# Gated sign-weight FFN, three-tap convolution, block attention and a second FFN

A Trainium2 kernel in Tile, and a series of changes to it. Each change is traced through the code, then its result is given.

Rows of `x` are held in 128-row tiles; the first `Ffn` normalises each row, routes it, scales it, multiplies it by the sign weights `sw`, and adds half the result and half the bias in place. The half bias lies in `hbias`, which is loaded once, scaled in place by ScalarE, and added to a row by the accumulating DMA in `add_bias`; the second `Ffn` uses the same tile. `begin` is built under `tc.manual_schedule()`, so its first rows keep the order of the code, with small steps hung between matmuls through `beside` tables; `run` then handles the other rows. The normalised rows pass through a six-output Winograd convolution, attention inside blocks of 128, a projection, and the second `Ffn`. Tile generates the semaphore waits for data from recorded reads and writes, and pools such as `xring`, `xnp` and `work1` bound how many tiles of a tag live at once.

## The inputs

The reference program's inputs, by name, type and shape:

~~~text
L0_attn_inputs: float32 [1, 2048, 1024]
L0_attn_conv_w: float32 [3, 1024, 768]
L0_attn_conv_b: float32 [768]
L0_attn_wq: float32 [256, 16, 64]
L0_attn_bq: float32 [16, 64]
L0_attn_wk: float32 [256, 16, 64]
L0_attn_bk: float32 [16, 64]
L0_attn_wv: float32 [256, 16, 64]
L0_attn_bv: float32 [16, 64]
L0_attn_wo: float32 [16, 64, 256]
L0_attn_bo: float32 [256]
L0_attn_proj_w: float32 [256, 1024]
L0_attn_proj_b: float32 [1024]
L0_ffn_weight: float32 [1024, 1024]
L0_ffn_bias: float32 [1024]
L0_ffn_gate_w: float32 [8, 1024]
L0_ffn_in_channel_scale: float32 [8, 1024]
L0_ffn_out_channel_scale: float32 [8, 1024]
~~~

## The kernel

This version passes the check below.

~~~python
from contextlib import ExitStack
import concourse.bass as bass
import concourse.tile as tile
from concourse import mybir
from concourse.bass import ds, ts
from concourse.masks import make_identity
from concourse._compat import with_exitstack
F32 = mybir.dt.float32
F32R = mybir.dt.float32r
DRAM = bass.MemoryType.DRAM
AF = mybir.ActivationFunctionType
ALU = mybir.AluOpType
AX = mybir.AxisListType
PSUM = bass.MemoryType.PSUM
P = 128
NB = 512
EPS = 1e-5
NEG_INF = -1.0e9
@with_exitstack
def kernel_body(
    ctx: ExitStack,
    tc: tile.TileContext,
    x: bass.AP,
    conv_w: bass.AP,
    conv_b: bass.AP,
    wq: bass.AP,
    bq: bass.AP,
    wk: bass.AP,
    bk: bass.AP,
    wv: bass.AP,
    bv: bass.AP,
    wo: bass.AP,
    bo: bass.AP,
    proj_w: bass.AP,
    proj_b: bass.AP,
    weight_t: bass.AP,
    bias: bass.AP,
    gate_t: bass.AP,
    ics: bass.AP,
    ocs: bass.AP,
    out: bass.AP,
):
    nc = tc.nc
    T, D = x.shape
    E = ics.shape[0]
    W, HE = wq.shape
    DH = 64
    NT = T // P
    DC = D // P
    NW = conv_w.shape[0]
    WC = W // P
    NHP = HE // P
    NG = T // NB
    BPG = NB // P
    NH2 = D // NB
    QC = 32
    QSCALE = 1.0 / (DH**0.5)
    def pool(stack, name, bufs, **kw):
        return stack.enter_context(tc.tile_pool(name=name, bufs=bufs, reuse_waits="tile", **kw))
    const = pool(ctx, "const", 1)
    spill = pool(ctx, "spill", 1, space=DRAM)
    small = pool(ctx, "small", 4)
    banks = {n: pool(ctx, f"ps_{n}", 2, space=PSUM) for n in ("mm", "acc", "tr", "sm")}
    def bank(kind, shape, name):
        return banks[kind].tile(shape, F32, name=name, tag=kind)
    fw = pool(ctx, "fw", 1)
    tables = fw.tile([P, NB], F32R, name="tables")
    assert NH2 == 2 and 16 * E == P
    hbias = fw.tile([P, D], F32, name="hbias")
    b1 = ctx.enter_context(ExitStack())
    cwp = pool(b1, "cwp", 6)
    ve = pool(b1, "ve", 1)
    wins = b1.enter_context(ExitStack())
    xwp = pool(wins, "xwp", 2, side="right")
    ring = b1.enter_context(ExitStack())
    sw = pool(ring, "sw1", 1, side="right").tile([P, DC, D], F32R, name="sw")
    xring = pool(ring, "xring", 8, side="right")
    xnp = pool(ring, "xnp", 3, side="right")
    x1 = {}
    def load_x(t):
        x1[t] = xring.tile([P, D], F32, name=f"x1_{t}", tag="x1")
        nc.sync.dma_start(out=x1[t], in_=x[ts(t, P), :])
    def pin(ins):
        tc.keep_in_program_order(ins)
    ident = const.tile([P, P], F32, name="ident")
    make_identity(nc, ident)
    nhalf = const.tile([P, 1], F32, name="nhalf")
    nc.gpsimd.memset(nhalf, -0.5)
    gate_sb = const.tile([P, DC, QC], F32, name="gate_sb")
    nc.gpsimd.memset(gate_sb, 0.0)
    fold = const.tile([P, E], F32, name="fold")
    lower = const.tile([P, 1], F32, name="lower")
    sides = const.tile([P, 1], F32, name="sides")
    def small_constants():
        nc.vector.tensor_copy(fold, ident[:, 0:E])
        for j in range(1, 4):
            nc.vector.tensor_tensor(fold, fold, ident[:, ds(j * QC, E)], ALU.add)
        half = ident.rearrange("p (g h j) -> p g h j", g=4, h=2)[:, :, 1, :]
        nc.vector.tensor_reduce(lower, half, AX.XY, ALU.add)
        nc.vector.tensor_scalar(sides, lower, -2.0, 1.0, ALU.mult, ALU.add)
    def table_loads(raw):
        for n, src in enumerate((ics, ocs)):
            for h in range(NH2):
                nc.gpsimd.dma_start(
                    out=raw[ts(2 * n + h, QC), :],
                    in_=src[:, ts(h, NB)].unsqueeze(0).broadcast_to([4, E, NB]),
                )
    def upper_terms(raw, upper, n):
        nc.scalar.copy(upper[ts(n, P // 2), :], raw[ts(n, P // 2), :])
    def lower_terms(raw, n):
        at = ts(n, P // 2)
        nc.vector.tensor_scalar(raw[at, :], raw[at, :], lower[at, :], None, ALU.mult)
    def table_terms(raw, upper, n):
        at = ts(n, P // 2)
        nc.vector.scalar_tensor_tensor(
            tables[at, :], upper[at, :].bitcast(F32), sides[at, :], raw[at, :], ALU.mult, ALU.add
        )
    conv_b_sb = const.tile([P, NW], F32, name="conv_b_sb")
    bq_sb = const.tile([P, NHP], F32, name="bq_sb")
    bk_sb = const.tile([P, NHP], F32, name="bk_sb")
    bv_sb = const.tile([P, NHP], F32, name="bv_sb")
    bo_sb = const.tile([P, WC], F32, name="bo_sb")
    def normalize(dst, src, name, pinned=False, on_vector=False):
        sums_of(dst, src, name, pinned, on_vector)()
    def sums_of(dst, src, name, pinned=False, on_vector=False):
        stats = small.tile([P, NH2, 6], F32, name=f"st_{name}", tag="stats")
        for h in range(NH2):
            ins = nc.vector.bn_stats(out=stats[:, h, :], in_=src[:, ts(h, NB)])
            if pinned:
                pin(ins)
        mv = small.tile([P, 2], F32, name=f"mv_{name}", tag="mv")
        nc.vector.bn_aggr(out=mv, in_=stats)
        rstd = small.tile([P, 1], F32, name=f"rs_{name}", tag="rstd")
        nc.vector.tensor_scalar(rstd, mv[:, 1:2], EPS, None, ALU.add)
        nc.gpsimd.tensor_tensor(rstd, rstd, nhalf, ALU.pow)
        if on_vector:
            def by_vector():
                for h in range(on_vector):
                    cols = ts(h, D // on_vector)
                    nc.vector.tensor_scalar(dst[:, cols], src[:, cols], mv[:, 0:1], rstd, ALU.subtract, ALU.mult)
            return by_vector
        shift = small.tile([P, 1], F32, name=f"sh_{name}", tag="shift")
        nc.gpsimd.tensor_scalar(shift, mv[:, 0:1], rstd, -1.0, ALU.mult, ALU.mult)
        return lambda: nc.scalar.activation(dst, src, AF.Identity, bias=shift, scale=rstd)
    class Ffn:
        def __init__(self, name, sw, work, xnp, first, end, row, ahead, after, between, beside, kept=1, leave=None):
            self.behind = False
            self.kept, self.leave = kept, leave or (lambda t, h: None)
            self.name, self.sw, self.work, self.xnp, self.first, self.end = name, sw, work, xnp, first, end
            self.row, self.ahead, self.after, self.between, self.beside = row, ahead, after, between, beside
            self.xns, self.xnTs, self.lgps, self.routs, self.rTs, self.oscs, self.ys = ({} for _ in range(7))
        def norm(self, t, pinned=False, on_vector=False):
            for n in range(t, min(t + 2, self.end)):
                self.ahead(n)
            self.norm_sums(t, pinned, on_vector)()
        def norm_sums(self, t, pinned=False, on_vector=False):
            self.xns[t] = self.xnp.tile([P, D], F32, name=f"xn_{self.name}_{t}", tag="xn")
            return sums_of(self.xns[t], self.row(t), f"{self.name}_{t}", pinned, on_vector)
        def add_bias(self, t):
            nc.gpsimd.dma_start(out=self.row(t), in_=hbias, accum_op=ALU.add)
        def transpose(self, t, copies=(nc.scalar.copy, nc.scalar.copy)):
            xn = self.xns.pop(t)
            xnT = self.work.tile([P, DC, P], F32, name=f"xnT_{self.name}_{t}", tag="xnT", bufs=3)
            for h, copy in enumerate(copies):
                tr = bank("tr", [P, 4, P], f"tr_{self.name}_{t}_{h}")
                for c in range(4):
                    nc.tensor.transpose(tr[:, c, :], xn[:, ts(4 * h + c, P)], ident)
                copy(xnT[:, 4 * h : 4 * h + 4, :], tr)
            self.xnTs[t] = xnT
        def gate(self, t):
            xnT = self.xnTs[t]
            lgp = bank("sm", [P, P], f"lgp_{self.name}_{t}")
            for c in range(DC):
                nc.tensor.matmul(
                    lgp[ts(c % 4, QC), :],
                    lhsT=gate_sb[:, c, :],
                    rhs=xnT[:, c, :],
                    start=(c < 4),
                    stop=(c >= DC - 4),
                )
            lgs = small.tile([P, P], F32, name=f"lgs_{self.name}_{t}", tag="lgs", bufs=2)
            nc.scalar.copy(lgs, lgp)
            self.lgps[t] = lgs
        def route(self, t, beside=lambda: None):
            lg = bank("sm", [P, E], f"lg_{self.name}_{t}")
            nc.tensor.matmul(lg, lhsT=self.lgps.pop(t), rhs=fold, start=True, stop=True)
            nmax = small.tile([P, 1], F32, name=f"nm_{self.name}_{t}", tag="nmax")
            nc.vector.tensor_reduce(nmax, lg, AX.X, ALU.max, negate=True)
            rout = small.tile([P, E], F32, name=f"ro_{self.name}_{t}", tag="rout")
            rsum = small.tile([P, 1], F32, name=f"rsum_{self.name}_{t}", tag="rsum")
            nc.scalar.activation(rout, lg, AF.Exp, bias=nmax, accum_out=rsum)
            beside()
            nc.vector.reciprocal(rsum, rsum)
            rhl = small.tile([P, 8, 2, E], F32R, name=f"rhl_{self.name}_{t}", tag="rhl")
            copies = rout.unsqueeze(1).broadcast_to([P, 8, E])
            nc.vector.tensor_scalar(rhl[:, :, 0, :], copies, rsum, None, ALU.mult)
            nc.vector.scalar_tensor_tensor(
                rhl[:, :, 1, :], copies, rsum, rhl[:, :, 0, :].bitcast(F32), ALU.mult, ALU.subtract
            )
            self.routs[t] = rhl
        def turn(self, t):
            rt = bank("sm", [P, P], f"rt_{self.name}_{t}")
            nc.tensor.transpose(rt, self.routs.pop(t).bitcast(F32).rearrange("p a b e -> p (a b e)"), ident)
            rT = small.tile([P, P], F32R, name=f"rT_{self.name}_{t}", tag="rT", bufs=2)
            nc.vector.tensor_copy(rT, rt)
            self.rTs[t] = rT
        def scale(self, t, copy=nc.scalar.copy, out=False, lows=(nc.gpsimd, nc.gpsimd)):
            xnT, rT = self.xnTs.pop(t), self.rTs[t]
            yhl = self.work.tile([P, 2, DC, P], F32R, name=f"y_{self.name}_{t}", tag="y")
            scs = [bank("tr", [P, 4, P], f"is_{self.name}_{t}_{h}") for h in range(NH2)]
            for c in range(4):
                for h, sc in enumerate(scs):
                    nc.tensor.matmul(
                        sc[:, c, :],
                        lhsT=tables[ts(h, QC), ts(c, P)],
                        rhs=rT[ts(h, QC), :],
                        start=True,
                        stop=True,
                    )
            if out:
                self.out_scale(t)
            for h, sc in enumerate(scs):
                y = xnT[:, 4 * h : 4 * h + 4, :]
                nc.vector.tensor_tensor(y, y, sc, ALU.mult)
                yh, yl = (yhl[:, n, 4 * h : 4 * h + 4, :] for n in range(2))
                copy(yh, y)
                lows[h].tensor_tensor(yl, y, yh.bitcast(F32), ALU.subtract)
            self.ys[t] = yhl
        def out_scale(self, t):
            rT = self.rTs.pop(t)
            osc = self.work.tile([P, D], F32, name=f"os_{self.name}_{t}", tag="osc")
            pos = [bank("acc", [P, NB], f"po_{self.name}_{t}_{h}") for h in range(NH2)]
            for h, po in enumerate(pos):
                rows = ts(NH2 + h, QC)
                nc.tensor.matmul(po, lhsT=rT[rows, :], rhs=tables[rows, :], start=True, stop=True)
            for h, po in enumerate(pos):
                nc.scalar.mul(osc[:, ts(h, NB)], po, 0.5)
            self.oscs[t] = osc
        def main(self, t, *halves, beside={}, apart=DC):
            y, xrow = self.ys[t], self.row(t)
            pms = {h: bank("mm", [P, NB], f"pm_{self.name}_{t}_{h}") for h in halves}
            for c, h in [(c, h) for c in range(apart) for h in halves] + [
                (c, h) for h in halves for c in range(apart, DC)
            ]:
                if h == halves[0] and c in beside:
                    beside[c]()
                for n in range(2):
                    ins = nc.tensor.matmul(
                        pms[h],
                        lhsT=y[:, n, c, :],
                        rhs=self.sw[:, c, ts(h, NB)],
                        start=(c == 0 and n == 0),
                        stop=(c == DC - 1 and n == 1),
                    )
                    if self.behind:
                        pin(ins)
                        self.behind = False
                if c == DC - 1:
                    o, xt = self.oscs[t][:, ts(h, NB)], xrow[:, ts(h, NB)]
                    nc.vector.tensor_tensor(pms[h], pms[h], o, ALU.mult)
                    nc.vector.tensor_tensor(xt, xt, pms[h], ALU.add)
                    self.leave(t, h)
            if NH2 - 1 in pms:
                del self.ys[t], self.oscs[t]
        def fill(self):
            a = self.first
            return [
                lambda: [(self.norm(t, t > a), self.add_bias(t)) for t in range(a, a + 3)],
                lambda: self.on(self.transpose, a),
                lambda: self.on(self.gate, a),
                lambda: (self.on(self.route, a), self.on(self.transpose, a + 1)),
                lambda: (self.on(self.turn, a), self.on(self.gate, a + 1)),
                lambda: self.scale(a, out=True),
                lambda: (self.on(self.route, a + 1), self.on(self.transpose, a + 2)),
                lambda: (self.on(self.turn, a + 1), self.norm(a + 3, True), self.add_bias(a + 3)),
            ]
        def on(self, stage, t, *more):
            if self.first <= t < self.end:
                stage(t, *more)
        def run(self, first):
            self.behind = first > self.first
            for t in range(first, self.end):
                if t + 2 not in self.lgps:
                    self.on(self.gate, t + 2)
                if t + 1 < self.end:
                    self.scale(t + 1, out=True)
                self.main(t, 0, beside={DC // 2: lambda: self.on(self.route, t + 2)})
                self.on(self.transpose, t + 3)
                self.on(self.between, t - 2)
                self.on(self.norm, t + 4, t < self.kept)
                self.on(self.add_bias, t + 4)
                self.main(t, 1, beside={DC // 2: lambda: self.on(self.turn, t + 2)})
                self.on(self.after, t - 1)
                self.beside(t)
    NK = 8
    SCALES = (1.0, -2.0 / 9, -2.0 / 9, 1.0 / 90, 1.0 / 90, 1.0 / 180, 1.0 / 180, 1.0)
    PAIRS = ((1, 2), (3, 4), (5, 6))
    QT = 3 * P // 6
    NQ = -(-T // 6)
    TRIPLES = -(-NT // 3)
    SIZES = [min(QT, NQ - n * QT) for n in range(TRIPLES)]
    ROW = QT + 1
    LEFT, RIGHT = 5 * ROW - 1, QT
    AT = (LEFT, *(j * ROW for j in range(6)), 1)
    KEPT = (TRIPLES - 2, TRIPLES - 1)
    win_dram = [spill.tile([P, DC, 6 * ROW], F32, name=f"win_{n}") for n in range(KEPT[0])]
    x2, x2ns, xws = {}, {}, {}
    V = {k: ve.tile([P, DC, NQ], F32, name=f"v_{k}", tag=f"v{k}") for k in (0, NK - 1)}
    def next_x(t):
        if t not in x1:
            load_x(t)
    def window(n):
        if n not in xws:
            xws[n] = xwp.tile([P, DC, 6 * ROW], F32, name=f"xw_{n}", tag="xw")
            if SIZES[n] < QT:
                rows6 = xws[n].rearrange("p c (k q) -> p c k q", q=ROW)
                nc.gpsimd.memset(rows6[:, :, :, SIZES[n] - 1 :], 0.0)
            else:
                nc.gpsimd.memset(xws[n][:, :, 2 * ROW - 1 :: ROW], 0.0)
            if n == 0:
                nc.gpsimd.memset(xws[n][:, :, LEFT : LEFT + 1], 0.0)
        return xws[n]
    def norm_x2(t):
        x2_sums(t)()
    def x2_sums(t):
        xn = x2ns[t] = xnp.tile([P, D], F32, name=f"x2n_{t}", tag="xn")
        x2[t] = spill.tile([P, D], F32, name=f"x2_{t}")
        nc.sync.dma_start(out=x2[t], in_=x1[t])
        return sums_of(xn, x1.pop(t), f"x2_{t}", on_vector=2 * (t + 1 == NT))
    def transpose_x2(t):
        xn = x2ns.pop(t)
        n, third = divmod(t, 3)
        xw = window(n)
        at = third * P
        head = -at % 6
        tail = (at + P) % 6
        for h in range(DC // 4):
            tr = bank("acc", [P, 4, P], f"tr2_{t}_{h}")
            for c in range(4):
                nc.tensor.transpose(tr[:, c, :], xn[:, ts(4 * h + c, P)], ident)
            rows6 = xw[:, 4 * h : 4 * h + 4, :].rearrange("p c (k q) -> p c k q", q=ROW)
            q, whole = (at + head) // 6, (P - head - tail) // 6
            copy = nc.scalar.copy
            copy(
                rows6[:, :, :, ds(q, whole)],
                tr[:, :, head : P - tail].rearrange("p c (q k) -> p c k q", k=6),
            )
            if head:
                copy(rows6[:, :, 6 - head : 6, q - 1], tr[:, :, 0:head])
            if tail:
                copy(rows6[:, :, 0:tail, q + whole], tr[:, :, P - tail : P])
        if third == 2 or t + 1 == NT:
            end_transform(n, 0)
        if third == 0 and n > 0:
            nc.gpsimd.tensor_copy(xws[n - 1][:, :, RIGHT : RIGHT + 1], xw[:, :, 0:1])
            if n - 1 not in KEPT:
                store_window(n - 1)
        if t == NT - 3:
            window(TRIPLES - 1)
        if third == 2 and n + 1 < TRIPLES:
            nc.gpsimd.tensor_copy(window(n + 1)[:, :, LEFT : LEFT + 1], xw[:, :, LEFT + QT : LEFT + ROW])
    def tokens(xw, n):
        return [xw[:, :, ds(at, SIZES[n])] for at in AT]
    def columns(k, n):
        return V[k][:, :, ds(n * QT, SIZES[n])]
    def end_transform(n, k, pinned=False):
        d = tokens(xws[n], n)
        a, b, c, e = (d[0], d[2], d[4], d[6]) if k == 0 else (d[7], d[5], d[3], d[1])
        v = columns(k, n)
        kept = pin if pinned else lambda ins: None
        kept(nc.vector.tensor_tensor(v, c, b, ALU.subtract))
        kept(nc.vector.scalar_tensor_tensor(v, v, 5.25, a, ALU.mult, ALU.add))
        kept(nc.vector.tensor_tensor(v, v, e, ALU.subtract))
    def store_window(n):
        end_transform(n, NK - 1)
        nc.sync.dma_start(out=win_dram[n], in_=xws[n])
    def load_window(n, pl):
        xws[n] = pl.tile([P, DC, 6 * ROW], F32, name=f"xl_{n}", tag="xw")
        nc.scalar.dma_start(out=xws[n], in_=win_dram[n])
    VT = 3
    def transform(n, k, tf, into=columns):
        _, d1, d2, d3, d4, d5, d6, _ = tokens(xws[n], n)
        a, b = into(k, n), into(k + 1, n)
        tmp = tf.tile([P, DC, QT], F32, name=f"vt_{n}_{k}", tag="vt", bufs=VT)[:, :, 0 : SIZES[n]]
        f, even, odd, last = {
            1: (-4.25, 1.0, 1.0, 1.0),
            3: (-5.0, 0.25, 4.0, 0.5),
            5: (-1.25, 4.0, 0.25, 2.0),
        }[k]
        nc.vector.scalar_tensor_tensor(a, d4, f, d2, ALU.mult, ALU.add)
        nc.vector.scalar_tensor_tensor(a, a, even, d6, ALU.mult, ALU.add)
        nc.vector.scalar_tensor_tensor(tmp, d3, f, d1, ALU.mult, ALU.add)
        nc.vector.scalar_tensor_tensor(tmp, d5, odd, tmp, ALU.mult, ALU.add)
        nc.vector.scalar_tensor_tensor(b, tmp, -last, a, ALU.mult, ALU.add)
        nc.vector.scalar_tensor_tensor(a, tmp, last, a, ALU.mult, ALU.add)
    WORDER = [*range(2 * WC, NW), *range(2 * WC)]
    def beside(t):
        if t >= NT - 3:
            for i in (2 * (t - NT + 3), 2 * (t - NT + 3) + 1):
                load_g(WORDER[i], 0, pinned=True)
    gs, us, ms = {}, {}, {}
    def load_g(w, *taps, pinned=False):
        for j in taps:
            gs[w, j] = cwp.tile([P, DC, P], F32, name=f"g_{w}_{j}", tag="cw")
            ins = nc.sync.dma_start(out=gs[w, j], in_=conv_w[w, :, j])
            if pinned:
                pin(ins)
    qkv_dram = [spill.tile([P, T], F32, name=f"qkv_{w}") for w in range(NW)]
    def taps_begin(w, ks, up):
        b = up.tile([P, DC, P], F32, name=f"u_{w}_{ks[1]}", tag=f"u{ks[1]}")
        us.setdefault(w, {})[ks[1]] = b
        if ks[0] == 1:
            pin(nc.gpsimd.dma_start(out=b, in_=conv_w[w, :, 0]))
            nc.gpsimd.dma_start(out=b, in_=conv_w[w, :, 2], accum_op=ALU.add)
        else:
            four, one = (2, 0) if ks[0] == 3 else (0, 2)
            nc.scalar.mul(b, gs[w, four], 4.0)
            nc.gpsimd.dma_start(out=b, in_=conv_w[w, :, one], accum_op=ALU.add)
    def taps_end(w, ks, up):
        a = us[w][ks[0]] = up.tile([P, DC, P], F32, name=f"u_{w}_{ks[0]}", tag=f"u{ks[0]}")
        b = us[w][ks[1]]
        f = 1.0 if ks[0] == 1 else 2.0
        pin(nc.vector.scalar_tensor_tensor(a, gs[w, 1], f, b, ALU.mult, ALU.add))
        pin(nc.vector.scalar_tensor_tensor(b, gs[w, 1], -f, b, ALU.mult, ALU.add))
    turns = iter(range(NW * NK))
    accs = {}
    FIRST = 4 * QT
    def product_columns(w, k, uk, lo, hi):
        if (w, k) not in accs:
            accs[w, k] = bank(("mm", "acc")[next(turns) // 2 % 2], [P, NQ], f"cv_{w}_{k}")
        for c in range(DC):
            nc.tensor.matmul(
                accs[w, k][:, lo:hi],
                lhsT=uk[:, c, :],
                rhs=V[k][:, c, lo:hi],
                start=(c == 0),
                stop=(c == DC - 1),
            )
    def product(w, k, uk, mp):
        product_columns(w, k, uk, FIRST if (w, k) in accs else 0, NQ)
        acc = accs.pop((w, k))
        m = ms.setdefault(w, {})
        m[k] = mp.tile([P, NQ], F32, name=f"m_{w}_{k}", tag=f"m{k}", bufs=NW if k in (0, NK - 1) else 1)
        if k == 1:
            nc.scalar.activation(m[k], acc, AF.Identity, bias=conv_b_sb[:, w : w + 1], scale=SCALES[k])
        else:
            nc.scalar.mul(m[k], acc, SCALES[k])
    def conv_ends(mp, tf, up, xs):
        at0 = KEPT[0] * QT
        y6 = mp.tile([P, NQ, 6], F32, name="kept", tag="y6", bufs=1).rearrange("p q j -> p (q j)")
        kept = y6[:, 0 : 2 * DC * (NQ - at0)].rearrange("p (k c q) -> p k c q", k=2, c=DC)
        def aside(k, n):
            return kept[:, k - 5, :, ds(n * QT - at0, SIZES[n])]
        jobs = [
            *((n, k) for n in KEPT for k in (1, 3, 5)),
            *((n, k) for n in range(KEPT[0]) for k in (1, 3)),
        ]
        loads = {(KEPT[0], 5): (1, xwp), (KEPT[1], 5): (2, xwp), (0, 3): (3, xs)}
        load_window(0, xs)
        begun = WORDER[0]
        taps_begin(begun, PAIRS[2], up)
        for at in range(2 * NW):
            last, i = divmod(at, NW)
            w = WORDER[i]
            product(w, last * (NK - 1), gs[w, 2 * last], mp)
            if at == 0:
                for n in KEPT:
                    end_transform(n, NK - 1, True)
            if not last:
                load_g(w, 2)
                if w == begun:
                    taps_begin(w, PAIRS[0], up)
                    taps_begin(w, PAIRS[1], up)
            elif i == 0:
                load_g(w, 1)
            elif i < 4:
                load_g(WORDER[1], (1, 2, 0)[i - 1])
            share = len(jobs) * at // (2 * NW), len(jobs) * (at + 1) // (2 * NW)
            for n, k in jobs[slice(*share)]:
                transform(n, k, tf, aside if k == 5 else columns)
                if (n, k) in loads:
                    load_window(*loads[n, k])
        return kept
    def last_transforms(tf, kept):
        for k in PAIRS[-1]:
            V[k] = ve.tile([P, DC, NQ], F32, name=f"v_{k}", tag=f"v{0 if k == 5 else NK - 1}")
            nc.scalar.copy(V[k][:, :, KEPT[0] * QT :], kept[:, k - 5])
        for n in (1, 2, 3, 0):
            transform(n, 5, tf)
            if n == 1:
                load_window(0, xwp)
    def outputs(w, mp):
        m = ms[w]
        y = mp.tile([P, NQ, 6], F32, name=f"y6_{w}", tag="y6", bufs=1)
        s1, s2, s3 = (mp.tile([P, NQ], F32, name=f"c_{w}_{n}", tag=f"c{n}", bufs=1) for n in range(3))
        d1, d2, d3 = m[2], m[4], m[6]
        add, stt = nc.vector.tensor_tensor, nc.vector.scalar_tensor_tensor
        def both(s, d, k):
            add(s, m[k], m[k + 1], ALU.add)
            add(d, m[k], m[k + 1], ALU.subtract)
        both(s1, d1, 1)
        both(s2, d2, 3)
        add(m[0], m[0], s1, ALU.add)
        add(m[0], m[0], s2, ALU.add)
        add(m[7], m[7], d1, ALU.add)
        stt(m[7], d2, 32.0, m[7], ALU.mult, ALU.add)
        r1, r3 = m[1], m[3]
        stt(r1, d2, 2.0, d1, ALU.mult, ALU.add)
        stt(r3, s2, 4.0, s1, ALU.mult, ALU.add)
        stt(d1, d2, 8.0, d1, ALU.mult, ALU.add)
        stt(s1, s2, 16.0, s1, ALU.mult, ALU.add)
        both(s3, d3, 5)
        for j, (c, f, r) in enumerate(
            ((s3, 32.0, m[0]), (d3, 16.0, r1), (s3, 8.0, r3), (d3, 4.0, d1), (s3, 2.0, s1), (d3, 1.0, m[7]))
        ):
            stt(y[:, :, j], c, f, r, ALU.mult, ALU.add)
        nc.sync.dma_start(out=qkv_dram[w], in_=y.rearrange("p q j -> p (q j)")[:, 0:T])
    def begin(ffn, work):
        raws = {}
        def load_raw(c):
            pl, tag = (cwp, "cw") if c < 6 else (xring, "x1")
            raws[c] = pl.tile([P, D], F32, name=f"raw_{c}", tag=tag)
            nc.sync.dma_start(out=raws[c], in_=weight_t[ts(c, P), :])
        def sign(*chunks):
            for c in chunks:
                nc.scalar.activation(sw[:, c, :], raws[c], AF.Sign)
        rows = work.tile([P, D], F32, name="gate_rows", tag="osc")[0:DC, :]
        tmp = work.tile([P, D], F32, name="tables_raw", tag="osc")
        raw, upper = tmp[:, 0:NB], tmp[:, NB:D].bitcast(F32R)
        nc.scalar.dma_start(out=rows, in_=gate_t.rearrange("(c p) e -> c (p e)", p=P))
        load_x(0)
        load_x(1)
        for c in range(DC):
            load_raw(c)
            if c == 5:
                load_x(2)
        nc.sync.dma_start(out=hbias, in_=bias.broadcast_to([P, D]))
        load_x(3)
        load_x(4)
        load_x(5)
        table_loads(raw)
        small_constants()
        gt = bank("sm", [P, E, DC], "gt")
        for e in range(E):
            nc.tensor.transpose(gt[:, e, :], rows.rearrange("c (p e) -> c e p", e=E)[:, e, :], ident[0:DC, 0:DC])
        nc.scalar.copy(gate_sb[:, :, 0:E], gt.rearrange("p e c -> p c e"))
        on_vector = (nc.vector.tensor_copy,) * 2
        ffn.norm_sums(0, on_vector=2)()
        norm = ffn.norm_sums(1, on_vector=1)
        ffn.transpose(0)
        norm()
        ffn.gate(0)
        upper_terms(raw, upper, 0)
        ffn.route(0, lambda: lower_terms(raw, 0))
        table_terms(raw, upper, 0)
        ffn.transpose(1)
        ffn.turn(0)
        sign(0, 1)
        ffn.scale(0, lows=(nc.vector, nc.gpsimd))
        upper_terms(raw, upper, 1)
        lower_terms(raw, 1)
        table_terms(raw, upper, 1)
        ffn.gate(1)
        sign(2)
        norms = {}
        def part(*steps):
            def run():
                for stage, *a in steps:
                    stage(*a)
            return run
        def halve():
            nc.scalar.mul(hbias, hbias, 0.5)
        def sums(t, on_vector=False):
            norms[t] = ffn.norm_sums(t, on_vector=on_vector)
        def apply(t):
            norms.pop(t)()
        beside = {
            1: part((sign, 3), (ffn.route, 1), (sums, 2, 1)),
            2: part((sign, 4), (apply, 2)),
            3: part((ffn.turn, 1), (sign, 5)),
            4: part((sign, 6), (ffn.scale, 1), (sign, 7), (halve,), (ffn.add_bias, 1)),
            5: part((ffn.transpose, 2, on_vector), (sums, 3, 1)),
            6: part((ffn.out_scale, 0), (ffn.gate, 2)),
        }
        ffn.main(0, 0, 1, beside=beside, apart=DC - 2)
        ffn.add_bias(0)
        apply(3)
        ffn.out_scale(1)
        ffn.add_bias(2)
        rest = []
        ffn.main(1, 0, beside={
            2: part((ffn.route, 2), (sums, 4)),
            4: part((ffn.transpose, 3), (apply, 4), (ffn.add_bias, 4)),
            6: part((ffn.turn, 2)),
        })
        ffn.gate(3)
        ffn.scale(2, out=True)
        ffn.add_bias(3)
        ffn.main(1, 1, beside={
            3: part((ffn.route, 3), (ffn.transpose, 4)),
            5: part((ffn.turn, 3)),
            6: lambda: (rest.append(x2_sums(0)), sums(5)),
        })
        ffn.gate(4)
        rest[0]()
        apply(5)
        ffn.add_bias(5)
    with ExitStack() as ph:
        work = pool(ph, "work1", 2, side="right")
        ffn = Ffn("f1", sw, work, xnp, 0, NT, lambda t: x1[t], next_x, norm_x2, transpose_x2, beside)
        with tc.manual_schedule():
            begin(ffn, work)
        for dst, src in ((conv_b_sb, conv_b), (bq_sb, bq), (bk_sb, bk), (bv_sb, bv), (bo_sb, bo)):
            tc.keep_in_program_order(nc.sync.dma_start(out=dst, in_=src))
        ffn.run(2)
    norm_x2(NT - 1)
    transpose_x2(NT - 2)
    product_columns(WORDER[0], 0, gs[WORDER[0], 0], 0, FIRST)
    transpose_x2(NT - 1)
    product_columns(WORDER[1], 0, gs[WORDER[1], 0], 0, FIRST)
    ring.close()
    up = pool(b1, "up", 1)
    vm = pool(b1, "vm", 1)
    mp = pool(b1, "mp", 1)
    for k in range(1, 5):
        V[k] = vm.tile([P, DC, NQ], F32, name=f"v_{k}", tag=f"v{k}")
    xs = pool(wins, "xs", 1, side="right")
    tf = pool(wins, "tf", 1, side="right")
    kept = conv_ends(mp, tf, up, xs)
    for ks in PAIRS[:2]:
        taps_end(WORDER[0], ks, up)
    b2 = ctx.enter_context(ExitStack())
    qkvs = {}
    def load_qkv(g, pl):
        qkvs[g] = [pl.tile([P, WC, NB], F32, name=f"qkv_{g}_{n}", tag=f"qkv{n}") for n in range(3)]
        for w in WORDER:
            n, c = divmod(w, WC)
            nc.sync.dma_start(out=qkvs[g][n][:, c, :], in_=qkv_dram[w][:, ts(g, NB)])
    def load_rows(pl, w_dram, name, n):
        w_sb = pl.tile([P, w_dram.shape[0] // P, n], F32, name=name)
        pin(nc.sync.dma_start(out=w_sb, in_=w_dram.rearrange("(c p) n -> p c n", p=P)))
        return w_sb
    for i, w in enumerate(WORDER):
        for ks in PAIRS:
            for k in ks:
                product(w, k, us[w][k], mp)
            if i == 0 and ks[0] == 1:
                last_transforms(tf, kept)
                wins.close()
                taps_end(w, PAIRS[-1], up)
            if ks[0] == 1 and i + 2 < NW:
                load_g(WORDER[i + 2], 1, 2, 0)
            if i + 1 < NW:
                taps_begin(WORDER[i + 1], ks, up)
            if ks is PAIRS[-1]:
                outputs(w, mp)
            if i + 1 < NW:
                taps_end(WORDER[i + 1], ks, up)
        if i == 1:
            aw = pool(b2, "aw", 1, side="right")
            qkv0 = pool(b2, "qkv0", 1, side="right")
            wv_sb, wq_sb, wk_sb = (load_rows(aw, a, n, HE) for a, n in ((wv, "wv_sb"), (wq, "wq_sb"), (wk, "wk_sb")))
    load_qkv(0, qkv0)
    b1.close()
    b3 = ctx.enter_context(ExitStack())
    sw2 = pool(b3, "sw2", 1).tile([P, DC, D], F32R, name="sw2")
    f2 = ctx.enter_context(ExitStack())
    rring = pool(b3, "rring", 8)
    rows, x3 = {}, {}
    def load_rows2(t):
        if t in rows:
            return
        rows[t] = rring.tile([P, D], F32, name=f"xf_{t}", tag="x")
        nc.sync.dma_start(out=rows[t], in_=x3[t])
    def store(t):
        nc.sync.dma_start(out=out[ts(t, P), :], in_=rows.pop(t))
    def leave(t, h):
        if t + 1 == NT:
            nc.sync.dma_start(out=out[ts(t, P), ts(h, NB)], in_=rows[t][:, ts(h, NB)])
    with ExitStack() as ph:
        ow = pool(ph, "ow", 1)
        ap2 = pool(ph, "ap2", 2)
        ap4 = pool(ph, "ap4", 4)
        qkv1 = pool(b2, "qkv1", 1, side="right")
        load_qkv(1, qkv1)
        wo_sb, pw_sb = load_rows(ow, wo, "wo_sb", W), load_rows(ow, proj_w, "pw_sb", D)
        projb_sb = ow.tile([P, D], F32, name="projb_sb")
        pin(nc.sync.dma_start(out=projb_sb, in_=proj_b.broadcast_to([P, D])))
        PPV = NB // P
        steps = [(g, hp) for g in range(NG) for hp in range(NHP)]
        vhs, qks, prs, pTs, oTs, accs = {}, {}, {}, {}, {}, {}
        def stage_qkv(g, hp):
            if hp == 0 and g > 0 and g + 1 < NG:
                load_qkv(g + 1, (qkv0, qkv1)[(g + 1) % 2])
            if g == 2:
                raw = rring.tile([P, D], F32, name=f"raw2_{hp}", tag="x")
                nc.sync.dma_start(out=raw, in_=weight_t[ts(hp, P), :])
                nc.scalar.activation(sw2[:, hp, :], raw, AF.Sign)
            if hp == 1:
                for t in range(g * BPG, (g + 1) * BPG):
                    rows[t] = rring.tile([P, D], F32, name=f"xr_{t}", tag="x")
                    pin(nc.sync.dma_start(out=rows[t], in_=x2[t]))
            if 3 <= hp < 3 + BPG:
                xt = rows[g * BPG + hp - 3]
                pin(nc.gpsimd.tensor_tensor(xt, xt, projb_sb, ALU.add))
            for half in (0, 1) if (g, hp) == (0, 0) else (hp // PPV,) if hp % PPV == 0 and (g, hp) != (0, PPV) else ():
                vh = ap2.tile([P, BPG, NB], F32, name=f"vh_{g}_{half}", tag="vh")
                for b in range(BPG):
                    pv = bank("mm", [P, NB], f"pv_{g}_{half}_{b}")
                    for c in range(WC):
                        nc.tensor.matmul(
                            pv,
                            lhsT=qkvs[g][2][:, c, ts(b, P)],
                            rhs=wv_sb[:, c, ts(half, NB)],
                            start=(c == 0),
                            stop=(c == WC - 1),
                        )
                    if b % 2 == 0 or g == 0:
                        nc.scalar.copy(vh[:, b, :], pv)
                    else:
                        nc.vector.tensor_copy(vh[:, b, :], pv)
                vhs[g, half] = vh
            got = []
            for n, w_sb in enumerate((wq_sb, wk_sb)):
                pq = bank("mm", [P, NB], f"pq_{g}_{hp}_{n}")
                for c in range(WC):
                    nc.tensor.matmul(
                        pq,
                        lhsT=w_sb[:, c, ts(hp, P)],
                        rhs=qkvs[g][n][:, c, :],
                        start=(c == 0),
                        stop=(c == WC - 1),
                    )
                h = ap2.tile([P, NB], F32, name=f"qk_{g}_{hp}_{n}", tag=f"qk{n}")
                if n == 0:
                    nc.vector.tensor_scalar(h, pq, bq_sb[:, hp : hp + 1], QSCALE, ALU.add, ALU.mult)
                else:
                    nc.vector.tensor_scalar(h, pq, bk_sb[:, hp : hp + 1], None, ALU.add)
                got.append(h)
            qks[g, hp] = got
        def stage_softmax(g, hp):
            qh, kh = qks.pop((g, hp))
            sc = [bank("tr", [P, BPG, P], f"sc_{g}_{hp}_{j}") for j in range(2)]
            for b in range(BPG):
                for j in range(2):
                    nc.tensor.matmul(
                        sc[j][:, b, :],
                        lhsT=qh[ts(j, DH), ts(b, P)],
                        rhs=kh[ts(j, DH), ts(b, P)],
                        start=True,
                        stop=True,
                    )
            prs[g, hp] = []
            for j in range(2):
                p = ap4.tile([P, BPG, P], F32, name=f"p_{g}_{hp}_{j}", tag="p")
                nc.scalar.copy(p, sc[j])
                nc.gpsimd.affine_select(
                    out=p,
                    in_=p,
                    pattern=[[0, BPG], [-1, P]],
                    compare_op=ALU.is_ge,
                    fill=NEG_INF,
                    base=0,
                    channel_multiplier=1,
                )
                nmax = small.tile([P, BPG], F32, name=f"anm_{g}_{hp}_{j}", tag="anmax")
                nc.vector.tensor_reduce(nmax, p, AX.X, ALU.max, negate=True)
                asum = small.tile([P, BPG], F32, name=f"asum_{g}_{hp}_{j}", tag="asum")
                for b in range(BPG):
                    nc.scalar.activation(
                        p[:, b, :],
                        p[:, b, :],
                        AF.Exp,
                        bias=nmax[:, b : b + 1],
                        accum_out=asum[:, b : b + 1],
                    )
                nc.vector.reciprocal(asum, asum)
                nc.vector.tensor_tensor(p, p, asum.unsqueeze(2).broadcast_to([P, BPG, P]), ALU.mult)
                prs[g, hp].append(p)
        def stage_transpose(g, hp):
            pTs[g, hp] = []
            for j, p in enumerate(prs.pop((g, hp))):
                pt = bank("sm", [P, BPG, P], f"pt_{g}_{hp}_{j}")
                for b in range(BPG):
                    nc.tensor.transpose(pt[:, b, :], p[:, b, :], ident)
                pT = ap4.tile([P, BPG, P], F32, name=f"pT_{g}_{hp}_{j}", tag="pT")
                if j == 0:
                    nc.scalar.copy(pT, pt)
                else:
                    nc.vector.tensor_copy(pT, pt)
                pTs[g, hp].append(pT)
        def stage_values(g, hp):
            pT, vh = pTs.pop((g, hp)), vhs[g, hp // PPV]
            po = bank("sm", [P, BPG, P], f"ao_{g}_{hp}")
            for b in range(BPG):
                for j in range(2):
                    nc.tensor.matmul(
                        po[ts(j, DH), b, :],
                        lhsT=vh[:, b, ds((hp % PPV) * P + j * DH, DH)],
                        rhs=pT[j][:, b, :],
                        start=True,
                        stop=True,
                    )
            oT = ap2.tile([P, BPG, P], F32, name=f"oT_{g}_{hp}", tag="oT")
            nc.vector.tensor_scalar(oT, po, bv_sb[:, hp : hp + 1], None, ALU.add)
            oTs[g, hp] = oT
        def stage_wo(g, hp):
            oT = oTs.pop((g, hp)).rearrange("p b q -> p (b q)")
            if hp == 0:
                accs[g] = [bank("acc", [P, NB], f"acc_{g}_{m}") for m in range(WC)]
            for m in range(WC):
                nc.tensor.matmul(
                    accs[g][m],
                    lhsT=wo_sb[:, hp, ts(m, P)],
                    rhs=oT,
                    start=(hp == 0),
                    stop=(hp == NHP - 1),
                )
            if hp == NHP - 1:
                o2T = ap2.tile([P, WC, NB], F32, name=f"o2T_{g}", tag="o2T", bufs=1)
                for m in range(WC):
                    nc.scalar.activation(o2T[:, m, :], accs[g][m], AF.Identity, bias=bo_sb[:, m : m + 1])
                accs[g] = o2T
        def stage_proj(g):
            o2T = accs.pop(g)
            for b in range(BPG):
                for h in range(NH2):
                    pp = bank("mm", [P, NB], f"pp_{g}_{b}_{h}")
                    for m in range(WC):
                        nc.tensor.matmul(
                            pp,
                            lhsT=o2T[:, m, ts(b, P)],
                            rhs=pw_sb[:, m, ts(h, NB)],
                            start=(m == 0),
                            stop=(m == WC - 1),
                        )
                    xt = rows[g * BPG + b][:, ts(h, NB)]
                    nc.vector.tensor_tensor(xt, pp, xt, ALU.add)
                t = g * BPG + b
                x3[t] = spill.tile([P, D], F32, name=f"x3_{t}")
                nc.sync.dma_start(out=x3[t], in_=rows.pop(t))
        stages = (stage_qkv, stage_softmax, stage_transpose, stage_values, stage_wo)
        ended, parts = None, []
        for i in range(len(steps) + len(stages)):
            for n, stage in enumerate(stages):
                if 0 <= i - n < len(steps):
                    stage(*steps[i - n])
                if n == 0 and i == len(steps) - 1:
                    b2.close()
                    work = pool(f2, "work2", 2, side="right")
                    ffn = Ffn("f2", sw2, work, pool(f2, "xn2", 3, side="right"), 0, NT, lambda t: rows[t], load_rows2, store, lambda t: None, lambda t: None, NT, leave)
                    parts = ffn.fill()
                if n == 1 and ended is not None:
                    stage_proj(ended)
                    ended = None
                if n in (1, 3) and i >= len(steps) and parts:
                    parts.pop(0)()
            last = i - (len(stages) - 1)
            if 0 <= last < len(steps) and steps[last][1] == NHP - 1:
                ended = steps[last][0]
    for part in parts:
        part()
    ffn.run(0)
    f2.close()
    b3.close()
def kernel(**inputs):
    import numpy as _np
    import concourse.bacc as _bacc
    import concourse.tile as _tile
    from concourse import mybir as _mybir
    from concourse.bass_utils import run_bass_kernel_spmd as _run
    i = {
        n.replace("L0_attn_", "").replace("L0_ffn_", ""): _np.asarray(v) for n, v in inputs.items()
    }
    def columns(b):
        return b.reshape(-1, P).T
    d, w3 = i["conv_w"].shape[1:]
    w = i["wq"].shape[0]
    laid = {
        "x": i["inputs"].reshape(-1, d),
        "conv_w": i["conv_w"].reshape(3, d // P, P, w3 // P, P).transpose(3, 2, 0, 1, 4),
        "conv_b": columns(i["conv_b"]),
        "wq": i["wq"].reshape(w, -1),
        "bq": columns(i["bq"]),
        "wk": i["wk"].reshape(w, -1),
        "bk": columns(i["bk"]),
        "wv": i["wv"].reshape(w, -1),
        "bv": columns(i["bv"]),
        "wo": i["wo"].reshape(-1, w),
        "bo": columns(i["bo"]),
        "proj_w": i["proj_w"],
        "proj_b": i["proj_b"].reshape(1, d),
        "weight_t": i["weight"].T,
        "bias": i["bias"].reshape(1, d),
        "gate_t": i["gate_w"].T,
        "ics": i["in_channel_scale"],
        "ocs": i["out_channel_scale"],
    }
    nc = _bacc.Bacc("TRN2", target_bir_lowering=False, num_devices=1)
    arrays, args = {}, []
    for name, a in laid.items():
        a = _np.ascontiguousarray(a)
        arrays[f"in_{name}_dram"] = a
        args.append(
            nc.dram_tensor(f"in_{name}_dram", a.shape, _mybir.dt.from_np(a.dtype), kind="ExternalInput").ap()
        )
    args.append(nc.dram_tensor("out_0_dram", laid["x"].shape, _mybir.dt.float32, kind="ExternalOutput").ap())
    with _tile.TileContext(nc) as tc:
        kernel_body(tc, *args)
    r = _run(nc, [arrays], core_ids=[0])
    return r.results[0]["out_0_dram"].reshape(i["inputs"].shape)
~~~

## The check

Each version is built for the chip and then run in the instruction-level simulator with its race detector on. The run must end, and the outputs must be finite and agree with the reference within bounds. A version can fail by a data race (a PSUM bank conflict among them), a semaphore race, a deadlock, NaN or inf, wrong values, a read of memory that it has not written, or a refusal by the build. The simulator fills memory that was never written with NaN and refuses most reads of bytes that still belong to an earlier tile. Tile gives a tile its slot at its first write; tiles of one tag take their slots in the order in which the code first writes them, while other ready work may be reordered; a deadlock over slots is found when the kernel is built.

## Change 1, to the kernel above

~~~diff
--- before.py
+++ after.py
@@ -533,8 +533,8 @@
         for c in range(DC):
             load_raw(c)
             if c == 5:
-                load_x(2)
-        nc.sync.dma_start(out=hbias, in_=bias.broadcast_to([P, D]))
+                nc.sync.dma_start(out=hbias, in_=bias.broadcast_to([P, D]))
+        load_x(2)
         load_x(3)
         load_x(4)
         load_x(5)
~~~

In `begin`, the load of `hbias` moves up to directly after chunk 5 of `weight_t`, and `load_x(2)` moves down behind all eight `load_raw` calls. Two things are to be checked: whether the eight `x1` slots of `xring` serve `raw_6`, `raw_7` and `x1_0` to `x1_5` in the new first-write order without a stall, and whether `x1_2` and `hbias` are loaded before their first readers.

`raw_0` to `raw_5` go to `cwp`, which has 6 buffers, so only `raw_6` and `raw_7` share the tag `x1` with the rows. The first-write order of that tag is now `x1_0`, `x1_1`, `raw_6`, `raw_7`, then `x1_2` to `x1_5`. That is 8 tiles for the 8 slots of `xring`, so none of these loads needs a slot that another tile must give back. The next tile, `x1_6`, is asked for in `ffn.run(2)` through `norm` and `next_x`, after `sign` has been called on chunks 6 and 7 in entry 4. `hbias` lies in `fw` and takes no ring slot.

`x1_2` is first read by the `bn_stats` of `(sums, 2, 1)` in entry 1 of `main(0, 0, 1)`. `hbias` is first read by `halve` in entry 4. Both loads stand above `table_loads(raw)`, well before either reader. Tile records each read after its write and makes it wait for the DMA's completion, so swapping the two issues moves only the times.

Verdict: it passes the check.

Result: the version passed the check.

## Change 2, to the kernel above

~~~diff
--- before.py
+++ after.py
@@ -107,11 +107,9 @@
                 )
     def upper_terms(raw, upper, n):
         nc.scalar.copy(upper[ts(n, P // 2), :], raw[ts(n, P // 2), :])
-    def lower_terms(raw, n):
+    def table_terms(raw, upper, n):
         at = ts(n, P // 2)
         nc.vector.tensor_scalar(raw[at, :], raw[at, :], lower[at, :], None, ALU.mult)
-    def table_terms(raw, upper, n):
-        at = ts(n, P // 2)
         nc.vector.scalar_tensor_tensor(
             tables[at, :], upper[at, :].bitcast(F32), sides[at, :], raw[at, :], ALU.mult, ALU.add
         )
@@ -549,19 +547,21 @@
         norm = ffn.norm_sums(1, on_vector=1)
         ffn.transpose(0)
         norm()
+        upper_terms(raw, upper, 0)
+        table_terms(raw, upper, 0)
+        sign(0)
         ffn.gate(0)
-        upper_terms(raw, upper, 0)
-        ffn.route(0, lambda: lower_terms(raw, 0))
-        table_terms(raw, upper, 0)
+        ffn.route(0)
         ffn.transpose(1)
         ffn.turn(0)
-        sign(0, 1)
+        sign(1)
         ffn.scale(0, lows=(nc.vector, nc.gpsimd))
         upper_terms(raw, upper, 1)
-        lower_terms(raw, 1)
         table_terms(raw, upper, 1)
         ffn.gate(1)
         sign(2)
+        nc.scalar.mul(hbias, hbias, 0.5)
+        ffn.add_bias(0)
         norms = {}
         def part(*steps):
             def run():
@@ -597,9 +597,10 @@
         ffn.scale(2, out=True)
         ffn.add_bias(3)
         ffn.main(1, 1, beside={
+            1: lambda: rest.append(x2_sums(0)),
             3: part((ffn.route, 3), (ffn.transpose, 4)),
-            5: part((ffn.turn, 3)),
-            6: lambda: (rest.append(x2_sums(0)), sums(5)),
+            5: part((sums, 5)),
+            6: part((ffn.turn, 3)),
         })
         ffn.gate(4)
         rest[0]()
~~~

The table steps are merged and those of the first half moved ahead of `gate(0)`, a halving of `hbias` and an `add_bias(0)` are placed before `main(0, 0, 1)`, and `x2_sums(0)` and `sums(5)` move earlier in `main(1, 1)`. Two things are to be checked: whether `x2n_0` and `xn_f1_5` get their `xn` slots in order, and whether `hbias` is halved exactly once and added exactly once to each row.

`xnp` has 3 slots, given at first write. `x2n_0` is first written by `rest[0]()` and `xn_f1_5` by `apply(5)`, both after `ffn.gate(4)` and in that order. By then `transpose(2)`, `transpose(3)` and `transpose(4)` have read the three earlier `xn` tiles, the last in entry 3 of `main(1, 1)`. The slots come free in order, so this place holds.

`hbias` is loaded with the whole bias. The new `nc.scalar.mul(hbias, hbias, 0.5)` leaves 0.5 of it, and `ffn.add_bias(0)` adds that to row 0. The `beside` table of `main(0, 0, 1)` is unchanged and still calls `(halve,)` in entry 4, which leaves 0.25. Tile orders that write after the first addition's read, so no race arises; the factor is simply wrong. `add_bias(1)`, the later calls for rows 2 onward and all those of the second `Ffn` add 0.25 where 0.5 is due.

A second fault is the surviving `ffn.add_bias(0)` after `main(0, 0, 1)`, which brings row 0 to 0.75. Values are compared only at the end, so both faults meet there, the double halving in every row.

Verdict: it gives wrong values.

Result: the version gave wrong values.

~~~text
output 0 (1, 2048, 1024): relative error 2.158e-02 (under 2e-2 is asked for); farthest at (0, 1810, 980): 26.102148056030273 for 24.902318954467773
~~~

## Change 3, to the kernel above

~~~diff
--- before.py
+++ after.py
@@ -575,11 +575,11 @@
         def apply(t):
             norms.pop(t)()
         beside = {
-            1: part((sign, 3), (ffn.route, 1), (sums, 2, 1)),
-            2: part((sign, 4), (apply, 2)),
-            3: part((ffn.turn, 1), (sign, 5)),
-            4: part((sign, 6), (ffn.scale, 1), (sign, 7), (halve,), (ffn.add_bias, 1)),
-            5: part((ffn.transpose, 2, on_vector), (sums, 3, 1)),
+            1: part((sign, 3)),
+            2: part((sums, 2, 1), (ffn.route, 1), (sign, 4)),
+            3: part((sign, 5), (apply, 2)),
+            4: part((ffn.turn, 1), (sign, 6, 7), (ffn.transpose, 2, on_vector)),
+            5: part((ffn.scale, 1), (ffn.add_bias, 1), (sums, 3, 1)),
             6: part((ffn.out_scale, 0), (ffn.gate, 2)),
         }
         ffn.main(0, 0, 1, beside=beside, apart=DC - 2)
~~~

The `beside` table of `main(0, 0, 1)` is rewritten, with `route(1)`, `turn(1)` and `scale(1)` each one entry later and `transpose(2)` ahead of `scale(1)`. Two things are to be checked: whether `hbias` holds half the bias before the first `add_bias`, and whether the `tr` banks and `xnT` slots taken by `transpose(2)` are freed without waiting on `scale(1)`.

`hbias` is written by two printed lines: the load from `bias.broadcast_to([P, D])` and the `nc.scalar.mul(hbias, hbias, 0.5)` inside `halve`. The old entry 4 held `(halve,)`. None of the six new entries names it, and nothing else calls it, so the function is defined and never run. `out_scale` still multiplies the matmul's factor by 0.5, while `add_bias(1)`, `add_bias(0)` and all later calls add the whole bias. The second `Ffn` reads the same `hbias`, so each row gains an extra half bias in both passes.

The `tr` tag has 2 banks. Before `transpose(2)` in entry 4 they served `scale(0)`, whose multiplies by `sc` come before `main(0, 0, 1)`; the vector copies of `transpose(2)` then empty them for `scale(1)` in entry 5. The tag `xnT` has 3 slots, and `xnT_f1_0`, `xnT_f1_1` and `xnT_f1_2` take one each. Nothing there waits on `scale(1)`, so the kernel runs to its end and delivers outputs with a doubled bias term.

Verdict: it gives wrong values.

Result: the version gave wrong values.

~~~text
output 0 (1, 2048, 1024): relative error 4.406e-02 (under 2e-2 is asked for); farthest at (0, 1810, 980): 22.484390258789062 for 24.902318954467773
~~~

## Change 4, on top of change 1

~~~diff
--- before.py
+++ after.py
@@ -98,20 +98,20 @@
         half = ident.rearrange("p (g h j) -> p g h j", g=4, h=2)[:, :, 1, :]
         nc.vector.tensor_reduce(lower, half, AX.XY, ALU.add)
         nc.vector.tensor_scalar(sides, lower, -2.0, 1.0, ALU.mult, ALU.add)
-    def table_loads(raw):
+    def table_loads(tmp):
+        raw = tmp[:, 0, 0:NB]
         for n, src in enumerate((ics, ocs)):
             for h in range(NH2):
                 nc.gpsimd.dma_start(
                     out=raw[ts(2 * n + h, QC), :],
                     in_=src[:, ts(h, NB)].unsqueeze(0).broadcast_to([4, E, NB]),
                 )
+        return raw
     def upper_terms(raw, upper, n):
         nc.scalar.copy(upper[ts(n, P // 2), :], raw[ts(n, P // 2), :])
-    def lower_terms(raw, n):
+    def table_terms(raw, upper, n):
         at = ts(n, P // 2)
         nc.vector.tensor_scalar(raw[at, :], raw[at, :], lower[at, :], None, ALU.mult)
-    def table_terms(raw, upper, n):
-        at = ts(n, P // 2)
         nc.vector.scalar_tensor_tensor(
             tables[at, :], upper[at, :].bitcast(F32), sides[at, :], raw[at, :], ALU.mult, ALU.add
         )
@@ -524,9 +524,9 @@
         def sign(*chunks):
             for c in chunks:
                 nc.scalar.activation(sw[:, c, :], raws[c], AF.Sign)
+        tmp = work.tile([P, 2, D], F32, name="tables_raw", tag="y")
+        upper = work.tile([P, 2, D], F32R, name="tables_upper", tag="y")[:, 0, 0:NB]
         rows = work.tile([P, D], F32, name="gate_rows", tag="osc")[0:DC, :]
-        tmp = work.tile([P, D], F32, name="tables_raw", tag="osc")
-        raw, upper = tmp[:, 0:NB], tmp[:, NB:D].bitcast(F32R)
         nc.scalar.dma_start(out=rows, in_=gate_t.rearrange("(c p) e -> c (p e)", p=P))
         load_x(0)
         load_x(1)
@@ -538,7 +538,7 @@
         load_x(3)
         load_x(4)
         load_x(5)
-        table_loads(raw)
+        raw = table_loads(tmp)
         small_constants()
         gt = bank("sm", [P, E, DC], "gt")
         for e in range(E):
@@ -549,41 +549,40 @@
         norm = ffn.norm_sums(1, on_vector=1)
         ffn.transpose(0)
         norm()
+        upper_terms(raw, upper, 0)
+        table_terms(raw, upper, 0)
+        sign(0)
         ffn.gate(0)
-        upper_terms(raw, upper, 0)
-        ffn.route(0, lambda: lower_terms(raw, 0))
-        table_terms(raw, upper, 0)
+        ffn.route(0)
         ffn.transpose(1)
         ffn.turn(0)
-        sign(0, 1)
+        sign(1)
         ffn.scale(0, lows=(nc.vector, nc.gpsimd))
         upper_terms(raw, upper, 1)
-        lower_terms(raw, 1)
         table_terms(raw, upper, 1)
         ffn.gate(1)
         sign(2)
+        nc.scalar.mul(hbias, hbias, 0.5)
+        ffn.add_bias(0)
         norms = {}
         def part(*steps):
             def run():
                 for stage, *a in steps:
                     stage(*a)
             return run
-        def halve():
-            nc.scalar.mul(hbias, hbias, 0.5)
         def sums(t, on_vector=False):
             norms[t] = ffn.norm_sums(t, on_vector=on_vector)
         def apply(t):
             norms.pop(t)()
         beside = {
-            1: part((sign, 3), (ffn.route, 1), (sums, 2, 1)),
-            2: part((sign, 4), (apply, 2)),
-            3: part((ffn.turn, 1), (sign, 5)),
-            4: part((sign, 6), (ffn.scale, 1), (sign, 7), (halve,), (ffn.add_bias, 1)),
-            5: part((ffn.transpose, 2, on_vector), (sums, 3, 1)),
+            1: part((sign, 3)),
+            2: part((sums, 2, 1), (ffn.route, 1), (sign, 4)),
+            3: part((sign, 5), (apply, 2)),
+            4: part((ffn.turn, 1), (sign, 6, 7), (ffn.transpose, 2, on_vector)),
+            5: part((ffn.scale, 1), (ffn.add_bias, 1), (sums, 3, 1)),
             6: part((ffn.out_scale, 0), (ffn.gate, 2)),
         }
         ffn.main(0, 0, 1, beside=beside, apart=DC - 2)
-        ffn.add_bias(0)
         apply(3)
         ffn.out_scale(1)
         ffn.add_bias(2)
@@ -597,9 +596,10 @@
         ffn.scale(2, out=True)
         ffn.add_bias(3)
         ffn.main(1, 1, beside={
+            1: lambda: rest.append(x2_sums(0)),
             3: part((ffn.route, 3), (ffn.transpose, 4)),
-            5: part((ffn.turn, 3)),
-            6: lambda: (rest.append(x2_sums(0)), sums(5)),
+            5: part((sums, 5)),
+            6: part((ffn.turn, 3)),
         })
         ffn.gate(4)
         rest[0]()
~~~

The one `osc` tile `tables_raw` becomes two `y` tiles, `tables_raw` and `tables_upper`; the first table half, the halving of `hbias` and `add_bias(0)` come earlier, and the `beside` tables of `main(0, 0, 1)` and `main(1, 1)` are reordered. Two things are to be checked: whether row 0 receives the halved `hbias` exactly once, and whether both `y` slots can be released before `scale(0)` and `scale(1)` first write theirs in program order.

`nc.scalar.mul(hbias, hbias, 0.5)` stands once, before `main(0, 0, 1)`, and `halve` is gone. `ffn.add_bias(0)` follows it, and the call after `main` is deleted. As written, row 0 would receive 0.5 of the bias once in the first `Ffn`.

Tag `y` of `work1` has 2 slots. `table_loads(tmp)` first writes `tables_raw` and `upper_terms(raw, upper, 0)` first writes `tables_upper`, so both are taken. `scale(0)` then needs a third for `y_f1_0`, whose first write is `copy(yh, y)` on ScalarE. A slot returns only after its tile's last access, and for both tables that is `table_terms(raw, upper, 1)`, below `scale(0)`.

`begin` keeps program order. `table_terms(raw, upper, 1)` needs rows 64 to 127 of `upper`, written by `upper_terms(raw, upper, 1)`, which is behind the waiting copy on ScalarE. On VectorE it is also behind the subtraction of `lows[0]`, which reads `yh`. The copy waits for a slot, the slot for the table step, the table step for the copy. `sign(6, 7)` is behind it too, so `raw_6` and `raw_7` keep their `x1` slots, the six unfinished rows keep the others, and `x1_6` gets none.

Verdict: it deadlocks.

Result: the version deadlocked.

~~~text
DeadlockException: Deadlock detected!
Tile xw_2_1444 (needed by I-1445, InstMemset from kernel.py::319) is waiting for a slot of tag 'xw' of pool 'xwp' (bufs=2); all of that tag's slots are held by xw_0_687, xw_1_999.
Tile y_f1_0_264 (needed by I-276, InstTensorCopy from kernel.py::226) is waiting for a slot of tag 'y' of pool 'work1' (bufs=2); all of that tag's slots are held by tables_raw_133, tables_upper_134.
Tile x1_6_704 (needed by I-705, InstDMACopy from kernel.py::82) is waiting for a slot of tag 'x1' of pool 'xring' (bufs=8); all of that tag's slots are held by raw_6_154, raw_7_156, x1_0_137, x1_1_139, x1_2_158, x1_3_160, x1_4_162, x1_5_164.
If the tiles on a line above must be live at the same time, raise bufs= for their tag or give some of them another tag.
  line 908, in kernel: with _tile.TileContext(nc) as tc:
~~~

## Change 5, to the kernel above

~~~diff
--- before.py
+++ after.py
@@ -597,9 +597,10 @@
         ffn.scale(2, out=True)
         ffn.add_bias(3)
         ffn.main(1, 1, beside={
+            1: lambda: rest.append(x2_sums(0)),
             3: part((ffn.route, 3), (ffn.transpose, 4)),
-            5: part((ffn.turn, 3)),
-            6: lambda: (rest.append(x2_sums(0)), sums(5)),
+            5: part((sums, 5)),
+            6: part((ffn.turn, 3)),
         })
         ffn.gate(4)
         rest[0]()
~~~

In `main(1, 1)`, `x2_sums(0)` moves from entry 6 to entry 1, `sums(5)` from 6 to 5, and `turn(3)` from 5 to 6. Two things are to be checked: whether `x1_0` holds both halves of its result and its bias when `x2_sums(0)` reads it, and whether the `small` tiles held for `rest[0]()` and `apply(5)` leave enough slots for the steps between.

`x1_0` is written by the final `nc.vector.tensor_tensor(xt, xt, pms[h], ALU.add)` for h = 0 and h = 1 of `main(0, 0, 1)`, then by `ffn.add_bias(0)`, with `hbias` halved in entry 4. All three stand above `main(1, 1)`. `x2_sums(0)` in entry 1 reads the tile by a store to `x2[0]` and by two `bn_stats`. Tile records these reads after the writes, so they wait for the additions and for the accumulating DMA's semaphore, whose full count means the data has landed according to the Trainium skill's page "DMA: Bandwidth & Descriptors". No later line takes `x1[0]`.

The tags `stats`, `mv`, `rstd` and `shift` of `small` have 4 slots each. `rest[0]()` keeps one `rstd` and one `shift`, and `apply(5)` keeps another of each: 2 of 4. Between them `route(3)` uses `nmax`, `rout`, `rsum` and `rhl`, `turn(3)` uses `rT` and `gate(4)` uses `lgs`, all other tags. `turn(3)` in entry 6 still follows `route(3)` in entry 3. `x2n_0` and `xn_f1_5` are first written after `transpose(4)`, with the three earlier `xn` tiles read.

Verdict: it passes the check.

Result: the version passed the check.
